# A change to a kernel

A Trainium2 kernel in raw Bass. Each change is traced through the code before it is run; then its result is given, and at the end why.

## The inputs

From the reference program:

~~~python
kernel_name = 'mk_cond_seq_d2_seqx_r8_b96f96'
~~~

The reference program's inputs, by name, type and shape:

~~~text
x: float32 [2, 512, 144]
cond_1152: float32 [2, 144]
L0_cond_ln1_w: float32 [144]
L0_cond_ln1_b: float32 [144]
L0_cond_wq: float32 [144, 144]
L0_cond_wk: float32 [144, 144]
L0_cond_wv: float32 [144, 144]
L0_cond_wo: float32 [144, 144]
L0_cond_wo_b: float32 [144]
L0_cond_ln2_w: float32 [144]
L0_cond_ln2_b: float32 [144]
L0_cond_fc1_w: float32 [144, 576]
L0_cond_fc1_b: float32 [576]
L0_cond_fc2_w: float32 [576, 144]
L0_cond_fc2_b: float32 [144]
L0_cond_ada_w: float32 [144, 864]
L0_cond_ada_b: float32 [864]
L1_cond_w_adaln: float32 [144, 864]
L1_cond_b_adaln: float32 [864]
L1_cond_w_qkv: float32 [144, 432]
L1_cond_b_qkv: float32 [432]
L1_cond_w_proj: float32 [144, 144]
L1_cond_b_proj: float32 [144]
L1_cond_w_gate: float32 [144, 4]
L1_cond_w1: float32 [4, 144, 576]
L1_cond_b1: float32 [4, 576]
L1_cond_w2: float32 [4, 576, 144]
L1_cond_b2: float32 [4, 144]
~~~

## The kernel

This version passes the check below. Parts that the changes do not touch are left out, as marked.

~~~python
import concourse.bass as bass
from concourse import mybir
from contextlib import ExitStack
fp32 = mybir.dt.float32
bf16 = mybir.dt.bfloat16
ALU = mybir.AluOpType
ACT = mybir.ActivationFunctionType
AX = mybir.AxisListType
P = 128
B, S, D = 2, 512, 144
T = S // P
C = B * T
NH, HD = 16, 9
G4 = 4
NHG = NH // G4
NPAIR = B * NH // 2
DT = D - P
NPART = 6
TR_ = NPART * DT
TB_ = TR_ + 3
HID = 4 * D
E = 4
NM0 = -(-HID // P)
NM1 = E * HID // P
PW = 64
MXC = NPART * HD
NN = 2 * D + 2 * TR_
NG = 4 * D
NA = 4 * NN + NG
EPS = (1e-5, 1e-6)
Q_PART = ((0, 1, 2), (3, 4), (5,))
K_PART = ((0, 3, 5), (1, 4), (2,))
def two_blocks(nc, x, cond_t, consts, ada, rows, wqkv, w_tails, wo, w1, we_tails, w2, out):
    ctx = ExitStack()
    with ctx:
        def sb(name, shape, dt=fp32):
            return ctx.enter_context(nc.sbuf_tensor(name, shape, dt))
        def sem(name):
            return ctx.enter_context(nc.semaphore(name))
        A_PROB, A_KT, A_QT, A_QK = 0, 16384, 16384 + 8192, 16384 + 8192 + 4096
        arena = sb("arena", [P, A_QK + 8192])
        def f32(off, n):
            return arena[:, off:off + n]
        def b16(off, n):
            return arena[:, off:off + n].bitcast(bf16)
# ... lines 46 to 76 left out
        NW = 2 * 3 * D + HID + E
        w_src = f32(A_QT, NW)
        NS = NW - 3 * D
# ... lines 80 to 83 left out
        NE = E * HID
# ... lines 85 to 94 left out
        X = sb("X", [P, C, D])
# ... lines 96 to 107 left out
        NC_ = (P, 4, 4, 4, NM0 + NM1, E)
# ... lines 109 to 136 left out
        ps = ctx.enter_context(nc.psum_tensor("ps", [P, 8, 512], fp32))
        psb = [ps[:, n, :].bitcast(bf16) for n in range(8)]
        TRB, PVB = 7, 6
        NAMES = """x_in0 x_in1 cond_in consts_in ada1_in adat_in adag_in adar_in gb_in wo_in w2d_in wq_in wt_in
        wt2_in w1d_in et_in one_v ones_h wt_p
        we_in out_done id_b silu_a silu_v mod_mm mod_v cb_v gate_mm gates_v gated kt_zero qk_pad vs_pad
        wt_v et_v half_set ln_stats ln_aggr ln_ve ln_y ln_z ln_zt ln_ht ln_r
        qkv_mm qkv_ev xb o_tr oT_ev oTt_ev proj_mm x_new fc1_mm gelu fc2_mm lg_mm route ln_tail gates_a bias2 moe_mm
        moe_acc fin""".split()
        s = {n: sem(n) for n in NAMES}
        AT = """st ex sm mx nstep tq tk evq evk pv oev ot on vs spv spa spp qz""".split()
        a = [{n: sem(f"{n}{l}") for n in AT} for l in range(2)]
        block = ctx.enter_context(nc.Block())
        def pos(i, k):
            q, r = divmod(k, 4)
            hg = i + q
            return min(max(hg, 0), NHG - 1) if isinstance(i, int) else hg, r // 2, r % 2
        LOOP0, LOOPN = 4, 8
        def halves(eng, half, start):
            for h in range(start, LOOP0):
                half(0, h, True)
            with eng.Fori(0, LOOPN // 4) as i:
                for k in range(LOOP0, LOOP0 + 4):
                    half(i, k, False)
            for h in range(LOOP0 + LOOPN, NPAIR):
                half(0, h, True)
        def has(i, k, peeled, lo=0):
            return not peeled or lo <= 4 * i + k < NPAIR
        @block.sync
        def _(sp):
# ... lines 167 to 183 left out
            sp.dma_start(e_src[0:TR_, :], we_tails).then_inc(s["et_in"], 16)
            sp.wait_ge(a[1]["tq"], NPAIR)
            sp.dma_start(w1e, w1[0:P, HID:HID + NE]).then_inc(s["we_in"], 16)
            sp.dma_start(w2e, w2[HID:HID + NE, :].rearrange("(m p) d -> p m d", p=P)).then_inc(s["we_in"], 16)
# ... lines 188 to 192 left out
        def split_pool(pool, l, hg, b):
            for kq, where in ((0, Q_PART), (1, K_PART)):
                v = qkv[:, b * T:(b + 1) * T, bass.ds(kq * D + hg * (G4 * HD), G4 * HD)]
                v4 = v.rearrange("p t (h d) -> p t h d", h=G4)
                r = spg[:, kq]
                r4 = r.rearrange("p t (h d) -> p t h d", h=G4)
                def put(g):
                    return qk[:, kq, b, :, bass.ds(hg * G4, G4), g * HD:(g + 1) * HD]
                yield v4, r4, put, where
        @block.gpsimd
        def _(pool):
            def rstd(n, b):
                pool.wait_ge(s["ln_ve"], 2 * n + b + 1)
                pool.tensor_tensor(ln4[:, 1, b, :], ln4[:, 0, b, :], minus_half[:, :], ALU.pow).then_inc(s["ln_y"], 1)
# ... lines 207 to 221 left out
            def fold_gates():
                pool.wait_ge(s["gates_a"], 3)
                pool.wait_ge(s["wo_in"], 32)
                pool.wait_ge(s["gb_in"], 16)
                for b in range(B):
                    for l in range(2):
                        pool.tensor_tensor(wog_m[:, b, l, :], wog_m[:, 1, l, :], graw[:, 2 * l, b, :], ALU.mult).then_inc(s["gated"], 1)
                        pool.tensor_tensor(wog_t[:, b, l, :], wog_t[:, 1, l, :], graw[0:DT, 2 * l, b, :], ALU.mult).then_inc(s["gated"], 1)
                for b in range(B):
                    for n, sec in enumerate((0, 2, 1)):
                        pool.tensor_tensor(gbias[:, b, n, :], gbias[:, 1, n, :], graw[:, sec, b, :], ALU.mult).then_inc(s["gated"], 1)
                pool.wait_ge(s["gated"], 14)
            def fold_fc2():
                pool.wait_ge(s["w2d_in"], 32)
                for b in range(B):
                    for m in range(NM0):
                        r = P if m < NM0 - 1 else HID - P * (NM0 - 1)
                        pool.tensor_tensor(w2g[0:r, b, m, :], w2g[0:r, 1, m, :], graw[0:r, 1, b, :], ALU.mult).then_inc(s["gated"], 1)
            def add_bias(n):
                for c in range(C):
                    pool.tensor_tensor(X[:, c, :], X[:, c, :], gbias[:, c // T, n, :], ALU.add).then_inc(s["xb"], 1)
            for l in range(2):
                q = a[l]
                def stage_v(i, u, first):
                    if not first:
                        pool.wait_ge(q["pv"], 8 * i + 4 * u - 4)
                    v = qkv[:, u * T:(u + 1) * T, bass.ds(2 * D + i * (G4 * HD), G4 * HD)]
                    pool.tensor_copy(vS[:, u, :, :, 1:1 + HD], v.rearrange("p t (h d) -> p t h d", h=G4)).then_inc(q["vs"], 1)
# ... lines 250 to 264 left out
                def round_of(i):
                    for u in range(B):
                        split_group(i, u, 2 * i + (u - 2))
                        stage_v(i - 1, u, False)
                for u in range(B):
                    pool.wait_ge(s["qkv_ev"], 8 * l + 4 * u + 4)
                    split_group(1, u, u)
                    stage_v(0, u, True)
                with pool.Fori(2, NHG) as i:
                    round_of(i)
# ... lines 275 to 295 left out
        def _(act):
# ... lines 297 to 301 left out
            def modulate(n, b):
                if n == 0:
                    act.wait_ge(s["mod_v"], 6)
                elif n == 1:
                    act.wait_ge(s["mod_v"], MODV)
                act.wait_ge(s["ln_zt"], 4 * n + 2 * b + 1)
                act.activation(hT[:, b, :], ps[:, b, :], ACT.Identity,
                               scale=ab_m[:, n // 2, n % 2, 0, b:b + 1],
                               bias=ab_m[:, n // 2, n % 2, 1, b:b + 1]).then_inc(s["ln_ht"], 1)
                act.wait_ge(s["ln_zt"], 4 * n + 2 * b + 2)
                for d in (t_a, t_h):
                    act.activation(d[0:TR_, b, :], ps[0:TR_, 2 + b, :], ACT.Identity,
                                   scale=ab_t[:, n // 2, n % 2, 0, b:b + 1],
                                   bias=ab_t[:, n // 2, n % 2, 1, b:b + 1]).then_inc(s["ln_tail"], 1)
            act.wait_ge(s["wt_in"], 16)
            act.activation(w_a[0:TR_, 0:3 * D], w_src[0:TR_, 0:3 * D], ACT.Copy).then_inc(s["wt_p"], 1)
            for l in range(2):
# ... lines 319 to 325 left out
                def copies(b, kq, where):
                    v4 = qkv[:, b * T:(b + 1) * T, kq * D:kq * D + G4 * HD].rearrange("p t (h d) -> p t h d", h=G4)
                    act.wait_ge(s["qkv_ev"], 8 * l + 4 * b + 4)
                    for g in where[0][1:]:
                        act.activation(qk[:, kq, b, :, 0:G4, g * HD:(g + 1) * HD], v4, ACT.Copy).then_inc(q["spa"], 1)
                    act.wait_ge(q["spv"], 8 * b + 4 * kq + 2)
                    g = where[1][1]
                    act.activation(qk[:, kq, b, :, 0:G4, g * HD:(g + 1) * HD],
                                   spl[:, kq].rearrange("p t (h d) -> p t h d", h=G4), ACT.Copy).then_inc(q["spa"], 1)
                def projected(lo, hi):
                    for c in range(lo, hi):
                        act.wait_ge(s["qkv_mm"], 8 * l + c + 1)
                        act.activation(qkv[:, c, :], ps[:, QKV_BANK[c], 0:3 * D], ACT.Copy).then_inc(s["qkv_ev"], 1)
                def outputs_out(g):
                    act.wait_ge(q["pv"], 4 * g + 4)
                    act.activation(oS[:, :], ps[:, PVB, :], ACT.Copy).then_inc(q["oev"], 1)
                def half(i, k, peeled):
                    hg, b, pp = pos(i, k)
                    for j in range(T):
                        if has(i, k, peeled):
                            if j == 0 and not (peeled and 4 * i + k < 4):
                                act.wait_ge(q["pv"], 8 * i + 2 * (k - pp) - 4)
                            act.wait_ge(q["st"], 16 * i + 4 * k + j + 1)
                            act.activation(prob[:, b, 2 * pp:2 * pp + 2, j, :], ps[:, 2 * (j % 2):2 * (j % 2) + 2, :],
                                           ACT.Exp, scale=1.0 / 3.0).then_inc(q["ex"], 1)
                        if j == 0 and k % 2 == 0 and (not peeled or 4 <= 4 * i + k):
                            outputs_out(2 * i + (k - 4) // 2)
                        if j == 0 and peeled and k == NPAIR - 1:
                            outputs_out(6)
                        if j == 0 and has(i, k + 3, peeled):
                            hg3, b3, p3 = pos(i, k + 3)
                            act.wait_ge(q["tk"], 4 * i + k + 4)
                            if l == 0 and peeled and k == -3:
                                act.wait_ge(s["kt_zero"], 2)
                                act.wait_ge(s["wt_v"], 4)
                            for hh in range(2):
                                act.activation(kT[64 * hh:64 * hh + 64, b3, bass.ds(4 * hg3 + 2 * p3 + hh, 1), :],
                                               psb[TRB][64 * hh:64 * hh + 64, 0:S].rearrange("p (a s) -> p a s", a=1),
                                               ACT.Copy).then_inc(q["evk"], 1)
                            act.activation(qT[:, b3, bass.ds(2 * hg3 + p3, 1), :],
                                           psb[TRB][:, S:2 * S].rearrange("p (a s) -> p a s", a=1),
                                           ACT.Copy).then_inc(q["evk"], 1)
                projected(0, T)
                copies(0, 0, Q_PART)
                copies(0, 1, K_PART)
                half(0, -3, True)
                if l == 1:
                    modulate(2, 1)
                half(0, -2, True)
                projected(T, C)
                copies(1, 0, Q_PART)
                copies(1, 1, K_PART)
                half(0, -1, True)
                if l == 0:
                    for n in range(3):
                        w = min(3, 8 - 3 * n) * D
                        act.wait_ge(s["gate_mm"], min(3 * n + 3, 8))
                        to = (we_tail[:, :].bitcast(fp32)[:, n * w:(n + 1) * w] if n < 2 else
                              g_last[:, :, :].rearrange("p b d -> p (b d)"))
                        act.activation(to, ps[:, GATE_BANK[n], 0:w], ACT.Copy).then_inc(s["gates_a"], 1)
                halves(act, half, 0)
                outputs_out(7)
                for b in range(B):
                    act.wait_ge(s["o_tr"], 4 * l + 2 * b + 1)
                    act.activation(oT[:, b, :], ps[:, b, :], ACT.Copy).then_inc(s["oT_ev"], 1)
                act.wait_ge(s["o_tr"], 4 * l + 4)
                act.activation(oTt[0:DT, 1, :], ps[0:DT, 3, :], ACT.Copy).then_inc(s["oTt_ev"], 1)
                modulate(2 * l + 1, 0)
                if l == 0:
                    for n in range(B * NM0):
                        b, m = divmod(n, NM0)
                        r = P if m < NM0 - 1 else HID - P * (NM0 - 1)
                        act.wait_ge(s["fc1_mm"], n + 1)
                        act.activation(hm0[0:r, b, m, :], ps[0:r, 4 + n % 4, :], ACT.Gelu, bias=b1c[0:r, m:m + 1]).then_inc(s["gelu"], 1)
                        if n == NM0 - 1:
                            modulate(1, 1)
                else:
                    for n in range(B * NM1):
                        b, m = divmod(n, NM1)
# ... lines 405 to 413 left out
        def _(v):
            def parts_of_weights(src, ta, tb, tc, dst, name, at, rows=TR_):
                v.tensor_copy(ta, src).then_inc(s[name], 1)
                v.wait_ge(s[name], at + 1)
                v.scalar_tensor_tensor(tb, ta, pick[0:rows, 2:3], src, ALU.mult, ALU.add).then_inc(s[name], 1)
                v.wait_ge(s[name], at + 2)
                v.tensor_copy(tc, tb).then_inc(s[name], 1)
                v.wait_ge(s[name], at + 3)
                v.scalar_tensor_tensor(dst, tc, pick[0:rows, 3:4], tb, ALU.mult, ALU.add).then_inc(s[name], 1)
            def silu():
                v.wait_ge(s["silu_a"], 2)
                v.tensor_scalar(c_m[:, 2, :], c_m[:, 1, :], 1.0, None, ALU.add).then_inc(s["silu_v"], 1)
                v.tensor_scalar(c_t[0:DT, 2, :], c_t[0:DT, 1, :], 1.0, None, ALU.add).then_inc(s["silu_v"], 1)
                v.wait_ge(s["silu_v"], 2)
                v.reciprocal(c_m[:, 3, :], c_m[:, 2, :]).then_inc(s["silu_v"], 1)
                v.reciprocal(c_t[0:DT, 3, :], c_t[0:DT, 2, :]).then_inc(s["silu_v"], 1)
                v.wait_ge(s["silu_v"], 4)
                v.wait_ge(s["one_v"], 1)
                v.tensor_tensor(c_m[:, 4, :], c_m[:, 0, :], c_m[:, 3, :], ALU.mult).then_inc(s["silu_v"], 1)
                v.tensor_tensor(c_t[0:DT, 4, :], c_t[0:DT, 0, :], c_t[0:DT, 3, :], ALU.mult).then_inc(s["silu_v"], 1)
            def stats(n, b):
                for t in range(T):
                    if n == 0:
                        v.wait_ge(s[f"x_in{b}"], 16)
                    else:
                        v.wait_ge(s["x_new"], 8 * (n - 1) + b * T + t + 1)
                    v.bn_stats(st6[:, b, t, :], X[:, b * T + t, :]).then_inc(s["ln_stats"], 1)
                for t in range(T):
                    v.wait_ge(s["ln_stats"], 8 * n + 4 * b + t + 1)
                    v.bn_aggr(mv[:, b, t, :], st6[:, b, t, :]).then_inc(s["ln_aggr"], 1)
                v.wait_ge(s["ln_aggr"], 8 * n + 4 * b + 4)
                v.tensor_scalar(ln4[:, 0, b, :], mv[:, b, :, 1], EPS[n // 2], None, ALU.add).then_inc(s["ln_ve"], 1)
            def normalise(n, b):
                v.wait_ge(s["ln_y"], 2 * n + b + 1)
                for t in range(T):
                    v.tensor_scalar(z[:, b, t, 0:P], X[:, b * T + t, 0:P], mv[:, b, t, 0:1], ln4[:, 1, b, t:t + 1],
                                    ALU.subtract, ALU.mult).then_inc(s["ln_z"], 1)
                for t in range(T):
                    v.tensor_scalar(z[:, b, t, P:P + TR_].rearrange("p (g d) -> p g d", g=NPART),
                                    X[:, b * T + t, P:D].rearrange("p (g d) -> p g d", g=1).to_broadcast([P, NPART, DT]),
                                    mv[:, b, t, 0:1], ln4[:, 1, b, t:t + 1],
                                    ALU.subtract, ALU.mult).then_inc(s["ln_z"], 1)
            def tails(n, b):
                at = 6 * n + 3 * b
                v.wait_ge(s["ln_tail"], 4 * n + 2 * b + 2)
                v.scalar_tensor_tensor(t_b[0:TR_, b, :], t_a[0:TR_, b, :], pick[0:TR_, 0:1], t_h[0:TR_, b, :],
                                       ALU.mult, ALU.add).then_inc(s["ln_r"], 1)
                v.wait_ge(s["ln_r"], at + 1)
                v.tensor_copy(t_c[0:TR_, b, :], t_b[0:TR_, b, :]).then_inc(s["ln_r"], 1)
                v.wait_ge(s["ln_r"], at + 2)
                v.scalar_tensor_tensor(hR[0:TR_, b, :], t_c[0:TR_, b, :], pick[0:TR_, 1:2], t_b[0:TR_, b, :],
                                       ALU.mult, ALU.add).then_inc(s["ln_r"], 1)
            def modulation0(n, at):
                halves_ = ((sc1_m, ab_m, cm, 0, P), (sc1_t, ab_t, ct, 16, TR_))
                bank = 4 if n == 0 else 7
                for sc, ab, col, o, r in halves_:
                    v.tensor_scalar(sc[:, n, :], ps[0:r, bank, o + (2 * n + 1) * B:o + (2 * n + 2) * B], 1.0, None, ALU.add).then_inc(s["mod_v"], 1)
                v.wait_ge(s["mod_v"], at + 2)
                for sc, ab, col, o, r in halves_:
                    v.tensor_scalar(ab[:, 0, n, 0, :], sc[:, n, :], col[0:r, 2 * n:2 * n + 1], None, ALU.mult).then_inc(s["mod_v"], 1)
                    v.scalar_tensor_tensor(ab[:, 0, n, 1, :], sc[:, n, :], col[0:r, 2 * n + 1:2 * n + 2],
                                           ps[0:r, bank, o + 2 * n * B:o + (2 * n + 1) * B], ALU.mult, ALU.add).then_inc(s["mod_v"], 1)
            def modulation1():
                for ab, o, r in ((ab_m, 0, P), (ab_t, 16, TR_)):
                    cols = ps[0:r, 3, o + 4 * B:o + 8 * B].rearrange("p (n m b) -> p n m b", n=2, m=2)
                    v.tensor_scalar(ab[:, 1, :, 0, :], cols[:, :, 1, :], 1.0, None, ALU.add).then_inc(s["mod_v"], 1)
                    v.tensor_copy(ab[:, 1, :, 1, :], cols[:, :, 0, :]).then_inc(s["mod_v"], 1)
            def split_tails(at, lo, hi):
                cs, n = slice(lo, hi), hi - lo
                parts_of_weights(w_src[0:TB_, cs], w_a[0:TB_, 0:n], w_b[0:TB_, 0:n], w_c[0:TB_, 0:n], w_tail[0:TB_, cs], "wt_v", at, TB_)
# ... lines 484 to 500 left out
            for l in range(2):
                q = a[l]
                if l == 0:
                    tails(0, 0)
                    tails(0, 1)
                    v.wait_ge(s["mod_mm"], 2)
                    modulation0(1, 6)
# ... lines 508 to 513 left out
                    v.tensor_copy(cb_t[0:DT + 1], c_t[:, 4, :].rearrange("p (b o) -> p b o", o=1).to_broadcast([DT + 1, B, P])).then_inc(s["cb_v"], 1)
                def first_group(b):
                    v.wait_ge(s["qkv_ev"], 8 * l + 4 * b + 4)
                    for kq, where in ((0, Q_PART), (1, K_PART)):
                        at = 8 * b + 4 * kq
                        v4 = qkv[:, b * T:(b + 1) * T, kq * D:kq * D + G4 * HD].rearrange("p t (h d) -> p t h d", h=G4)
                        r4 = spl[:, kq].rearrange("p t (h d) -> p t h d", h=G4)
                        def put(g):
                            return qk[:, kq, b, :, 0:G4, g * HD:(g + 1) * HD]
                        v.tensor_copy(put(where[0][0]), v4).then_inc(q["spv"], 1)
                        v.wait_ge(q["spv"], at + 1)
                        if b == 1:
                            v.wait_ge(q["spa"], 3 * (kq + 1))
                        v.tensor_tensor(r4, v4, put(where[0][0]), ALU.subtract).then_inc(q["spv"], 1)
                        v.wait_ge(q["spv"], at + 2)
                        v.tensor_copy(put(where[1][0]), r4).then_inc(q["spv"], 1)
                        v.wait_ge(q["spv"], at + 3)
                        v.tensor_tensor(put(where[2][0]), r4, put(where[1][0]), ALU.subtract).then_inc(q["spv"], 1)
                def over_sum(g):
                    v.wait_ge(q["ot"], g + 1)
                    v.reciprocal(rc[:, :, :], ps[:, TRB, :].rearrange("p (t h c) -> p t h c", t=T, h=G4)[:, :, :, 0]).then_inc(q["on"], 1)
                def scaled(g, hg, b):
                    v.wait_ge(q["on"], 2 * g + 1)
                    v.tensor_tensor(o_tok[:, b * T:(b + 1) * T, bass.ds(hg * (G4 * HD), G4 * HD)].rearrange("p t (h d) -> p t h d", h=G4),
                                    ps[:, TRB, :].rearrange("p (t h c) -> p t h c", t=T, h=G4)[:, :, :, 1:1 + HD],
                                    rc[:, :, :].rearrange("p t (h o) -> p t h o", o=1).to_broadcast([P, T, G4, HD]),
                                    ALU.mult).then_inc(q["on"], 1)
                def half(i, k, peeled):
                    n4 = 4 * i + k
                    hg1, b1, p1 = pos(i, k + 1)
                    qm = qk[:, 0, b1, :, bass.ds(4 * hg1 + 2 * p1, 2), :]
                    m1 = mx[:, (k + 1) % 2]
                    do_q = has(i, k + 1, peeled)
                    at = 16 * i + 4 * (k + 1)
                    do_o = k % 2 == 1 and (not peeled or 5 <= n4 < NPAIR - 1)
                    if do_o:
                        over_sum(2 * i + (k - 5) // 2)
                    for n in range(8):
                        if has(i, k + 2, peeled):
                            v.wait_ge(q["sm"], 32 * i + 8 * (k + 2) + n + 1)
                            v.reduce_max(mx[:, k % 2, n // 2, n % 2:n % 2 + 1], ps[:, 4 + n % 2, :], AX.X).then_inc(q["mx"], 1)
                        if l == 1 and peeled and k == -2 and n == 3:
                            tails(2, 1)
                        if do_o and n == 0:
                            scaled(2 * i + (k - 5) // 2, *pos(i, k - 5)[0:2])
                        if do_q and n == 0:
                            v.wait_ge(q["mx"], 32 * i + 8 * (k + 1) + 8)
                            v.tensor_scalar(qm[:, :, :, MXC], m1, -1.0, None, ALU.mult).then_inc(q["nstep"], 1)
                        if do_q and n == 1:
                            v.wait_ge(q["nstep"], at + 1)
                            v.scalar_tensor_tensor(nmx[:, :, :], m1, -1.0, qm[:, :, :, MXC], ALU.mult, ALU.subtract).then_inc(q["nstep"], 1)
                        if do_q and n == 2:
                            v.wait_ge(q["nstep"], at + 2)
                            v.tensor_copy(qm[:, :, :, MXC + 1], nmx[:, :, :]).then_inc(q["nstep"], 1)
                        if do_q and n == 3:
                            v.wait_ge(q["nstep"], at + 3)
                            v.tensor_tensor(qm[:, :, :, MXC + 2], nmx[:, :, :], qm[:, :, :, MXC + 1], ALU.subtract).then_inc(q["nstep"], 1)
                        if do_q and n == 5:
                            v.wait_ge(q["tq"], n4 + 2)
                            v.tensor_copy(qT[:, b1, bass.ds(2 * hg1 + p1, 1), :],
                                          psb[TRB][:, 0:S].rearrange("p (a s) -> p a s", a=1)).then_inc(q["evq"], 1)
                    if peeled and n4 >= NPAIR - 2:
                        g = n4 - NPAIR + 7
                        over_sum(g)
                        scaled(g, g // 2, g % 2)
                first_group(0)
                half(0, -3, True)
                half(0, -2, True)
                first_group(1)
                if l == 0:
                    v.wait_ge(s["mod_mm"], 3)
                    modulation1()
                def projected(b):
                    for c in range(b * T, (b + 1) * T):
                        v.wait_ge(s["proj_mm"], 8 * l + c + 1)
                        v.wait_ge(s["xb"], 16 * l + c + 1)
                        v.tensor_tensor(X[:, c, :], ps[:, 4 + 2 * b + c % 2, 0:D], X[:, c, :], ALU.add).then_inc(s["x_new"], 1)
                halves(v, half, -1)
                v.wait_ge(s["o_tr"], 4 * l + 2)
                v.tensor_copy(oTt[0:DT, 0, :], ps[0:DT, 2, :]).then_inc(s["oTt_ev"], 1)
                over_sum(7)
                scaled(7, 3, 1)
                n = 2 * l + 1
                projected(0)
                stats(n, 0)
                projected(1)
                normalise(n, 0)
                stats(n, 1)
                tails(n, 0)
                normalise(n, 1)
                tails(n, 1)
                if l == 0:
                    def expert_tails(lo, hi):
                        for e in range(lo, hi):
                            cs = slice(e * HID, (e + 1) * HID)
                            if e:
                                v.wait_ge(s["et_v"], 4 * e)
                            parts_of_weights(e_src[0:TR_, cs], e_a[0:TR_], e_b[0:TR_], e_c[0:TR_], we_tail[0:TR_, cs], "et_v", 4 * e)
                    def mlp_out(b):
                        for c in range(b * T, (b + 1) * T):
                            v.wait_ge(s["fc2_mm"], c + 1)
                            v.wait_ge(s["xb"], 8 + c + 1)
                            v.tensor_tensor(X[:, c, :], ps[:, b + 2 * (c % 2), 0:D], X[:, c, :], ALU.add).then_inc(s["x_new"], 1)
                    v.wait_ge(s["et_in"], 16)
                    v.wait_ge(s["gated"], GATED)
                    expert_tails(0, 3)
                    mlp_out(0)
                    stats(2, 0)
                    expert_tails(3, E)
                    normalise(2, 0)
                    tails(2, 0)
                    mlp_out(1)
                    stats(2, 1)
                    normalise(2, 1)
            v.memset(below[:, :, :], 0.0).then_inc(s["bias2"], 1)
            for e in range(1, E):
                v.wait_ge(s["bias2"], e)
                v.memset(below[:, e, 0:e], 1.0).then_inc(s["bias2"], 1)
            v.wait_ge(s["lg_mm"], 1)
            v.tensor_copy(lg[:, :, :], ps[:, 0, 0:C * E].rearrange("p (c e) -> p c e", c=C)).then_inc(s["route"], 1)
            v.wait_ge(s["route"], 1)
            v.reduce_max(sm[:, 0, :], lg[:, :, :], AX.X).then_inc(s["moe_acc"], 1)
            v.wait_ge(s["moe_acc"], 1)
            v.tensor_tensor(lw[:, :, :], lg[:, :, :], sm[:, 0, :].rearrange("p (c o) -> p c o", o=1).to_broadcast([P, C, E]),
                            ALU.subtract).then_inc(s["route"], 1)
            r = 1
            def chain(ins):
                nonlocal r
                ins.then_inc(s["moe_acc"], 1)
                r += 1
                v.wait_ge(s["moe_acc"], r)
            v.wait_ge(s["bias2"], E)
# ... lines 646 to 661 left out
            for e in range(E):
                for c in range(C):
                    if e == 0:
                        v.tensor_scalar(acc[:, c, :], b2_row[:, 0, :], cw[:, c, 0:1], None, ALU.mult).then_inc(s["bias2"], 1)
                    else:
                        v.wait_ge(s["bias2"], E + (e - 1) * C + c + 1)
                        v.scalar_tensor_tensor(acc[:, c, :], b2_row[:, e, :], cw[:, c, e:e + 1], acc[:, c, :],
# ... lines 669 to 683 left out
        def _(pe):
            mm = nc.tensor.matmul
            def columns(l, n):
                bank = (4, 7, 3, 3)[2 * l + n]
                o = 0 if (l, n) == (0, 0) else NG + (2 * l + n) * NN
                for m in range(2):
                    at = (4 * l + 2 * n + m) * B
                    cs = slice(o + m * D, o + m * D + P)
                    mm(ps[:, bank, at:at + B], ada_m[:, cs], c_m[:, 4, :], start=True, stop=False)
                    mm(ps[:, bank, at:at + B], ada_t[0:DT + 1, cs], c_t[:, 4, :], start=False, stop=True)
                for m in range(2):
                    at = 16 + (4 * l + 2 * n + m) * B
                    cs = slice(o + 2 * D + m * TR_, o + 2 * D + (m + 1) * TR_)
                    mm(ps[0:TR_, bank, at:at + B], ada_m[:, cs], c_m[:, 4, :], start=True, stop=False)
                    last = mm(ps[0:TR_, bank, at:at + B], ada_t[0:DT + 1, cs], c_t[:, 4, :], start=False, stop=True)
                return last
            pe.wait_ge(s["ada1_in"], 16)
            pe.wait_ge(s["adat_in"], 16)
            pe.wait_ge(s["silu_v"], 6)
            columns(0, 0).then_inc(s["mod_mm"], 1)
            def gate_rows(lo, hi):
                pe.wait_ge(s["cb_v"], 2)
                pe.wait_ge(s["adag_in"], 16)
                for n in range(lo, hi):
                    g, b = divmod(n, B)
                    cs = slice(NN + g * D, NN + (g + 1) * D)
                    to = ps[:, GATE_BANK[n // 3], (n % 3) * D:(n % 3 + 1) * D]
                    mm(to, cb_m[:, b, :], ada_m[:, cs], start=True, stop=False)
                    last = mm(to, cb_t[0:DT + 1, b, :], ada_t[0:DT + 1, cs], start=False, stop=True)
                last.then_inc(s["gate_mm"], hi - lo)
            def transpose_z(n, b):
                pe.wait_ge(s["ln_z"], 16 * n + 8 * b + 4)
                if n == 0:
                    pe.wait_ge(s["consts_in"], 16)
                for t in range(T):
                    last = pe.transpose(ps[:, b, t * P:(t + 1) * P], z[:, b, t, 0:P], idf[:, :])
                last.then_inc(s["ln_zt"], 1)
                pe.wait_ge(s["ln_z"], 16 * n + 8 * b + 8)
                for t in range(T):
                    last = pe.transpose(ps[0:TR_, 2 + b, t * P:(t + 1) * P], z[:, b, t, P:P + TR_], idf[:, :])
                last.then_inc(s["ln_zt"], 1)
            def normed(n, b):
                pe.wait_ge(s["ln_ht"], 2 * n + b + 1)
                pe.wait_ge(s["ln_r"], 3 * (2 * n + b + 1))
            for l in range(2):
                q = a[l]
                if l == 0:
                    transpose_z(0, 0)
                    transpose_z(0, 1)
                    pe.wait_ge(s["adar_in"], 16)
                    columns(0, 1).then_inc(s["mod_mm"], 1)
                    pe.wait_ge(s["wq_in"], 16)
                    pe.wait_ge(s["wt_p"], 4)
                    pe.wait_ge(s["mod_v"], 6)
                else:
                    pe.wait_ge(s["gelu"], B * NM0)
                    pe.wait_ge(s["ones_h"], 1)
                def project(lo, hi):
                    kr = TB_ if l else TR_
                    for c in range(lo, hi):
                        b, t = divmod(c, T)
                        normed(2 * l, b)
                        if l == 0 and c == 3:
                            pe.wait_ge(s["mod_v"], 12)
                        if c >= T:
                            pe.wait_ge(s["qkv_ev"], 8 * l + max(4, c - 1))
                        to = ps[:, QKV_BANK[c], 0:3 * D]
                        mm(to, hT[:, b, t * P:(t + 1) * P], wq_m[:, l, :], start=True, stop=False)
                        mm(to, hR[0:kr, b, t * P:(t + 1) * P],
                           w_tail[0:kr, 3 * D * l:3 * D * (l + 1)], start=False, stop=True).then_inc(s["qkv_mm"], 1)
                project(0, T)
                if l == 0:
                    normed(0, 1)
                    columns(1, 0)
                    columns(1, 1).then_inc(s["mod_mm"], 1)
                else:
                    transpose_z(2, 1)
                def ready_kq(i, k, peeled):
                    n3 = 4 * i + k + 3
                    if not has(i, k + 3, peeled):
                        return
                    if not (peeled and n3 == 0):
                        pe.wait_ge(q["evk"], 12 * i + 3 * (k + 3))
                    if not (peeled and n3 < 3):
                        pe.wait_ge(q["evq"], 4 * i + k + 1)
                    if k % 2 == 1 and (not peeled or n3 >= 8):
                        pe.wait_ge(q["on"], 4 * i + 2 * ((k - 3) // 2))
                    if peeled and n3 < 4:
                        b3 = n3 // 2
                        pe.wait_ge(q["spv"], 8 * b3 + 8)
                        pe.wait_ge(q["spa"], 6 * b3 + 6)
                        if l == 1:
                            pe.wait_ge(q["qz"], 1)
                        else:
                            pe.wait_ge(s["qk_pad"], 2)
                        pe.wait_ge(s["qkv_ev"], 8 * l + 4 * b3 + 4)
                        pe.wait_ge(s["id_b"], 1)
                    else:
                        pe.wait_ge(q["spp"], 14 * (2 * i + (k + 3) // 2 - 1))
                def ready_max(i, k, peeled):
                    if not has(i, k + 1, peeled):
                        return
                    pe.wait_ge(q["nstep"], 16 * i + 4 * (k + 1) + 4)
                    if peeled and k % 2 == 1 and k + 3 >= NPAIR:
                        pe.wait_ge(q["on"], 2 * ((k - 3) // 2))
                    pe.wait_ge(q["evk"], min(12 * i + 3 * (k + 4), 3 * NPAIR) if peeled else 12 * i + 3 * (k + 4))
                def outputs_to_tokens(g):
                    last_ = isinstance(g, int) and g >= 5
                    pe.wait_ge(q["evq"], NPAIR if last_ else 2 * g + 6)
                    if last_:
                        pe.wait_ge(q["on"], 2 * g)
                    pe.wait_ge(q["oev"], g + 1)
                    for t in range(T):
                        last = pe.transpose(ps[:, TRB, t * P:(t + 1) * P], oS[:, t * P:(t + 1) * P], idf[:, :])
                    last.then_inc(q["ot"], 1)
                def head_outputs(m, g, u):
                    c, h0 = m // 2, (m % 2) * (S // 2)
                    if m == 0:
                        pe.wait_ge(q["vs"], g + 1)
                        if isinstance(g, int):
                            if l == 0:
                                pe.wait_ge(s["vs_pad"], 2)
                        if not (isinstance(g, int) and g == 0):
                            pe.wait_ge(q["oev"], g)
                    if m % 2 == 0:
                        pe.wait_ge(q["ex"], 8 * g + 5 + c)
                    for h in range(G4):
                        last = mm(ps[32 * h:32 * h + 32, PVB, h0:h0 + S // 2], vS[:, u, c, h, :],
                                  prob[:, u, h, c, h0:h0 + S // 2], start=(m == 0), stop=(c == T - 1),
                                  tile_position=(0, 32 * h), skip_group_check=True)
                    if m % 2:
                        last.then_inc(q["pv"], 1)
                def half(i, k, peeled):
                    n4 = 4 * i + k
                    hg, b, pp = pos(i, k)
                    hg1, b1, p1 = pos(i, k + 1)
                    hg2, b2, p2 = pos(i, k + 2)
                    hg3, b3, p3 = pos(i, k + 3)
                    odd = k % 2 == 1
                    def score_for_max(j, hh):
                        n = 2 * j + hh
                        if not (peeled and n4 == -2 and n < 2):
                            pe.wait_ge(q["mx"], 32 * i + 8 * (k + 2) + n - 1)
                        mm(ps[:, 4 + hh, :], qT[:, b2, bass.ds(2 * hg2 + p2, 1), j * P:(j + 1) * P],
                           kT[:, b2, bass.ds(4 * hg2 + 2 * p2 + hh, 1), :], start=True, stop=True).then_inc(q["sm"], 1)
                    def transposes_kq():
                        if has(i, k + 3, peeled):
                            if not has(i, k + 2 * odd, peeled):
                                ready_kq(i, k, peeled)
                            for w, kq in ((0, 1), (1, 0)):
                                for t in range(T):
                                    last = pe.transpose(psb[TRB][:, w * S + t * P:w * S + (t + 1) * P],
                                                        qk[:, kq, b3, t, bass.ds(4 * hg3 + 2 * p3, 2), :], idb[:, :])
                            last.then_inc(q["tk"], 1)
                    for j in range(T):
                        if has(i, k + 2, peeled):
                            if j == 0:
                                pe.wait_ge(q["evk"], 12 * i + 3 * (k + 3))
                            score_for_max(j, 0)
                        if has(i, k, peeled):
                            if j == 0:
                                pe.wait_ge(q["evq"], n4 + 1)
                                if l == 0 and peeled and k == 0:
                                    pe.wait_ge(s["gates_a"], 3)
                                    pe.wait_ge(s["mod_v"], MODV)
                            if not (peeled and n4 == 0 and j < 2):
                                pe.wait_ge(q["ex"], 16 * i + 4 * k + j - 1)
                            for hh in range(2):
                                if j == 0 and hh == 1 and not odd:
                                    ready_kq(i, k, peeled)
                                last = mm(ps[:, 2 * (j % 2) + hh, :],
                                          kT[:, b, bass.ds(4 * hg + 2 * pp + hh, 1), j * P:(j + 1) * P],
                                          qT[:, b, bass.ds(2 * hg + pp, 1), :], start=True, stop=True)
                            last.then_inc(q["st"], 1)
                        if j == 0 and not odd:
                            transposes_kq()
                        if l == 0 and peeled and k in (-2, -1):
                            gate_rows(4 * (k + 2) + j, 4 * (k + 2) + j + 1)
                        if peeled and k == -2 and j >= 2:
                            project(2 * j, 2 * j + 2)
                        if has(i, k + 2, peeled):
                            if j == 0 and odd:
                                ready_kq(i, k, peeled)
                            if j == 2:
                                ready_max(i, k, peeled)
                            score_for_max(j, 1)
                        if peeled and k >= NPAIR - 2:
                            if j == 3 and k == NPAIR - 2:
                                outputs_to_tokens(5)
                            if j == 2 and k == NPAIR - 1:
                                outputs_to_tokens(6)
                            for m in LAST_PIECES[k - NPAIR + 2][j]:
                                head_outputs(m, k - NPAIR + 8, k % 2)
                        elif 4 * odd + j and (not peeled or n4 >= 2 + odd):
                            sl = 4 * odd + j
                            g = 2 * i + (k - 2 - odd) // 2
                            u = ((k - 2 - odd) // 2) % 2
                            for m in ((6, 7) if sl == 7 else (sl - 1,)):
                                head_outputs(m, g, u)
                        if j == 0 and odd:
                            transposes_kq()
                        if j == 2 and has(i, k + 1, peeled):
                            if not has(i, k + 2, peeled):
                                ready_max(i, k, peeled)
                            for t in range(T):
                                last = pe.transpose(psb[TRB][:, t * P:(t + 1) * P],
                                                    qk[:, 0, b1, t, bass.ds(4 * hg1 + 2 * p1, 2), :], idb[:, :])
                            last.then_inc(q["tq"], 1)
                        if j == 3 and not odd and (not peeled or 4 <= n4 < NPAIR - 2):
                            outputs_to_tokens(2 * i + (k - 4) // 2)
                def transpose_heads(b):
                    if b == 0:
                        pe.wait_ge(q["ex"], 4 * NPAIR)
                    pe.wait_ge(q["on"], 14 + 2 * b)
                    for t in range(T):
                        last = pe.transpose(ps[:, b, t * P:(t + 1) * P], o_tok[:, b * T + t, 0:P], idf[:, :])
                    last.then_inc(s["o_tr"], 1)
                    for t in range(T):
                        last = pe.transpose(ps[0:DT, 2 + b, t * P:(t + 1) * P], o_tok[:, b * T + t, P:D], idf[:, :])
                    last.then_inc(s["o_tr"], 1)
                def project_heads(b):
                    pe.wait_ge(s["oT_ev"], 2 * l + b + 1)
                    pe.wait_ge(s["oTt_ev"], 2 * l + b + 1)
                    for c in range(b * T, (b + 1) * T):
                        t = c % T
                        if t >= 2:
                            pe.wait_ge(s["x_new"], 16 * l + c - 1)
                        to = ps[:, 4 + 2 * b + c % 2, 0:D]
                        mm(to, oT[:, b, t * P:(t + 1) * P], wog_m[:, b, l, :], start=True, stop=False)
                        mm(to, oTt[0:DT, b, t * P:(t + 1) * P], wog_t[:, b, l, :],
                           start=False, stop=True).then_inc(s["proj_mm"], 1)
                half(0, -3, True)
                halves(pe, half, -2)
                head_outputs(6, 7, 1)
                head_outputs(7, 7, 1)
# ... lines 919 to 925 left out
                if l == 0:
                    pe.wait_ge(s["w1d_in"], 16)
                    pe.wait_ge(s["wt_v"], 4)
                    def mlp_up(b):
                        normed(1, b)
                        if b == 0:
                            pe.wait_ge(s["x_new"], 8)
                        for m in range(NM0):
                            n = b * NM0 + m
                            r = P if m < NM0 - 1 else HID - P * (NM0 - 1)
                            if n >= 4:
                                pe.wait_ge(s["gelu"], n - 3)
                            mm(ps[0:r, 4 + n % 4, :], w1d[:, m * P:m * P + r], hT[:, b, :], start=True, stop=False)
                            mm(ps[0:r, 4 + n % 4, :], w_tail[0:TR_, 6 * D + m * P:6 * D + m * P + r], hR[0:TR_, b, :],
                               start=False, stop=True).then_inc(s["fc1_mm"], 1)
                    def mlp_down(b):
                        pe.wait_ge(s["gated"], GATED)
                        normed(1, b)
                        for c in range(b * T, (b + 1) * T):
# ... lines 945 to 947 left out
                            for m in range(NM0):
                                r = P if m < NM0 - 1 else HID - P * (NM0 - 1)
                                if t == 0:
                                    pe.wait_ge(s["gelu"], NM0 * b + m + 1)
# ... lines 952 to 959 left out
                    mlp_down(1)
                else:
                    pe.wait_ge(s["we_in"], 48)
                    pe.wait_ge(s["et_v"], 4 * E)
                    pe.wait_ge(s["x_new"], 24)
                    def up(b, lo, hi):
                        for m in range(lo, hi):
                            n = b * NM1 + m
                            normed(3, b)
                            if n >= 4:
                                pe.wait_ge(s["gelu"], B * NM0 + n - 3)
                            mm(ps[:, 4 + n % 4, :], w1e[:, m * P:(m + 1) * P], hT[:, b, :], start=True, stop=False)
                            mm(ps[:, 4 + n % 4, :], we_tail[0:TR_, m * P:(m + 1) * P], hR[0:TR_, b, :],
                               start=False, stop=True).then_inc(s["fc1_mm"], 1)
                    def gate_logits():
                        for c in range(C):
                            b, t = divmod(c, T)
                            mm(ps[:, 0, c * E:(c + 1) * E], hT[:, b, t * P:(t + 1) * P], gate_m[:, :], start=True, stop=False)
                            last = mm(ps[:, 0, c * E:(c + 1) * E], hR[0:TR_, b, t * P:(t + 1) * P],
                                      w_tail[0:TR_, 6 * D + HID:NW], start=False, stop=True)
                        last.then_inc(s["lg_mm"], 1)
                    def down(b):
                        for c in range(b * T, (b + 1) * T):
                            t = c % T
                            for e in range(E):
                                if c >= 1:
                                    pe.wait_ge(s["moe_acc"], ROUTE + (c - 1) * E + e + 1)
                                else:
                                    pe.wait_ge(s["route"], 1)
                                lo, hi = e * HID, (e + 1) * HID
                                while lo < hi:
                                    m, r0 = divmod(lo, P)
                                    r1 = min(P, r0 + hi - lo)
                                    pe.wait_ge(s["gelu"], B * NM0 + b * NM1 + m + 1)
                                    last = mm(ps[:, e, 0:D],
# ... lines 995 to 1007 left out
GATED = 8 + 6 + 2 * NM0
UP0 = 2
QKV_BANK = (4, 5, 6, 7, 6, 1, 6, 1)
GATE_BANK = (0, 2, 1)
LAST_PIECES = (((), (0, 1), (2, 3, 4), (5, 6, 7)), ((), (0, 1), (2, 3), (4, 5)))
MODV = 16
ROUTE = 1 + 3 * E + 7
_INS = ["x", "cond_t", "consts", "ada", "rows", "wqkv", "w_tails", "wo", "w1", "we_tails", "w2"]
def _lay_out(i):
# ... lines 1017 to 1019 left out
    def tail(w):
        return np.tile(w[P:D], (NPART, 1))
# ... lines 1022 to 1025 left out
    for w in ada:
        for lo in (0, 3):
            norms += [w[:, lo * D:(lo + 2) * D]] + [np.tile(w[:, m * D + P:(m + 1) * D], (1, NPART)) for m in (lo, lo + 1)]
# ... lines 1029 to 1062 left out
def kernel(**inputs):
# ... lines 1064 to 1070 left out
    for name in _INS:
        arr = _np.ascontiguousarray(laid[name])
        arrays[f"in_{name}"] = arr
        args.append(nc.dram_tensor(f"in_{name}", arr.shape, _mybir.dt.from_np(arr.dtype), kind="ExternalInput").ap())
    args.append(nc.dram_tensor("out_0", (B * S, D), _mybir.dt.float32, kind="ExternalOutput").ap())
# ... lines 1076 to 1079 left out
~~~

## The check

Each version is built for the chip and then run in the instruction-level simulator with its race detector on. The run must end, and the outputs must be finite and agree with the reference within bounds. A version can fail by a data race, a semaphore race, a deadlock, NaN or inf, wrong values, a read of memory that it has not written, or a refusal by the build. The simulator fills memory that was never written with NaN and refuses most reads of bytes that still belong to an earlier tile. The race detector takes semaphore waits and drains, with what follows from them, as order. Queue order serves between TensorE's matmuls and transposes, except in the row-tile case below; on another engine it does not order a compute instruction's write after an earlier compute instruction's read, whatever the distance. It also counts as data races, when nothing orders them, two engines on one PSUM bank and 32-partition quadrant, reads included; two matmuls from different row tiles of one tiling mode into one bank and quadrant; and two Pool instructions in which different Q7 cores both read or both write the same 16 partitions, the cores being counted from each operand's start partition. A wait on an engine's compute instruction covers its earlier compute instructions. Most reads of SBUF or PSUM bytes last written under another tensor's name are refused, padding included.

## Change 1, to the kernel above

~~~diff
--- before.py
+++ after.py
@@ -368,9 +368,9 @@
                 projected(0, T)
                 copies(0, 0, Q_PART)
                 copies(0, 1, K_PART)
-                half(0, -3, True)
                 if l == 1:
                     modulate(2, 1)
+                half(0, -3, True)
                 half(0, -2, True)
                 projected(T, C)
                 copies(1, 0, Q_PART)
@@ -552,8 +552,8 @@
                         if has(i, k + 2, peeled):
                             v.wait_ge(q["sm"], 32 * i + 8 * (k + 2) + n + 1)
                             v.reduce_max(mx[:, k % 2, n // 2, n % 2:n % 2 + 1], ps[:, 4 + n % 2, :], AX.X).then_inc(q["mx"], 1)
-                        if l == 1 and peeled and k == -2 and n == 3:
-                            tails(2, 1)
+                        if peeled and k == -1 and n == 3:
+                            first_group(1)
                         if do_o and n == 0:
                             scaled(2 * i + (k - 5) // 2, *pos(i, k - 5)[0:2])
                         if do_q and n == 0:
@@ -577,9 +577,10 @@
                         over_sum(g)
                         scaled(g, g // 2, g % 2)
                 first_group(0)
+                if l == 1:
+                    tails(2, 1)
                 half(0, -3, True)
                 half(0, -2, True)
-                first_group(1)
                 if l == 0:
                     v.wait_ge(s["mod_mm"], 3)
                     modulation1()
@@ -601,8 +602,9 @@
                 stats(n, 1)
                 tails(n, 0)
                 normalise(n, 1)
-                tails(n, 1)
-                if l == 0:
+                if l == 1:
+                    tails(3, 1)
+                else:
                     def expert_tails(lo, hi):
                         for e in range(lo, hi):
                             cs = slice(e * HID, (e + 1) * HID)
@@ -617,6 +619,7 @@
                     v.wait_ge(s["et_in"], 16)
                     v.wait_ge(s["gated"], GATED)
                     expert_tails(0, 3)
+                    tails(1, 1)
                     mlp_out(0)
                     stats(2, 0)
                     expert_tails(3, E)
@@ -786,7 +789,8 @@
                     pe.wait_ge(q["nstep"], 16 * i + 4 * (k + 1) + 4)
                     if peeled and k % 2 == 1 and k + 3 >= NPAIR:
                         pe.wait_ge(q["on"], 2 * ((k - 3) // 2))
-                    pe.wait_ge(q["evk"], min(12 * i + 3 * (k + 4), 3 * NPAIR) if peeled else 12 * i + 3 * (k + 4))
+                    n = 12 * i + 3 * (k + 4)
+                    pe.wait_ge(q["evk"], (6 if k == -1 else min(n, 3 * NPAIR)) if peeled else n)
                 def outputs_to_tokens(g):
                     last_ = isinstance(g, int) and g >= 5
                     pe.wait_ge(q["evq"], NPAIR if last_ else 2 * g + 6)
@@ -826,9 +830,10 @@
                             pe.wait_ge(q["mx"], 32 * i + 8 * (k + 2) + n - 1)
                         mm(ps[:, 4 + hh, :], qT[:, b2, bass.ds(2 * hg2 + p2, 1), j * P:(j + 1) * P],
                            kT[:, b2, bass.ds(4 * hg2 + 2 * p2 + hh, 1), :], start=True, stop=True).then_inc(q["sm"], 1)
+                    kq_at = 3 if peeled and k == -1 else 0
                     def transposes_kq():
                         if has(i, k + 3, peeled):
-                            if not has(i, k + 2 * odd, peeled):
+                            if not has(i, k + 2, peeled):
                                 ready_kq(i, k, peeled)
                             for w, kq in ((0, 1), (1, 0)):
                                 for t in range(T):
@@ -849,20 +854,16 @@
                             if not (peeled and n4 == 0 and j < 2):
                                 pe.wait_ge(q["ex"], 16 * i + 4 * k + j - 1)
                             for hh in range(2):
-                                if j == 0 and hh == 1 and not odd:
-                                    ready_kq(i, k, peeled)
                                 last = mm(ps[:, 2 * (j % 2) + hh, :],
                                           kT[:, b, bass.ds(4 * hg + 2 * pp + hh, 1), j * P:(j + 1) * P],
                                           qT[:, b, bass.ds(2 * hg + pp, 1), :], start=True, stop=True)
                             last.then_inc(q["st"], 1)
-                        if j == 0 and not odd:
-                            transposes_kq()
                         if l == 0 and peeled and k in (-2, -1):
                             gate_rows(4 * (k + 2) + j, 4 * (k + 2) + j + 1)
-                        if peeled and k == -2 and j >= 2:
-                            project(2 * j, 2 * j + 2)
+                        if peeled and k == -2 and j:
+                            project(*((4, 6), (6, 7), (7, 8))[j - 1])
                         if has(i, k + 2, peeled):
-                            if j == 0 and odd:
+                            if j == kq_at:
                                 ready_kq(i, k, peeled)
                             if j == 2:
                                 ready_max(i, k, peeled)
@@ -880,7 +881,7 @@
                             u = ((k - 2 - odd) // 2) % 2
                             for m in ((6, 7) if sl == 7 else (sl - 1,)):
                                 head_outputs(m, g, u)
-                        if j == 0 and odd:
+                        if j == kq_at:
                             transposes_kq()
                         if j == 2 and has(i, k + 1, peeled):
                             if not has(i, k + 2, peeled):
~~~

### Trace

1. The hunks in order.
- Act: `modulate(2, 1)` moves ahead of `half(0, -3)` (banks 1 and 3, `ln_ht`, `ln_tail`).
- Vector `half`: `tails(2, 1)` leaves k=-2, and `first_group(1)` enters k=-1 at n=3 (`spv`, `spl`, `qk`).
- Vector: `tails(2, 1)` now follows `first_group(0)`, and the old `first_group(1)` call goes.
- Vector: `tails(1, 1)` moves behind `expert_tails(0, 3)`; `tails(3, 1)` stays where it was.
- PE `ready_max`: the `evk` target becomes 6 for k=-1.
- PE: `kq_at` is 3 for peeled k=-1, else 0. It places `ready_kq` and `transposes_kq` (bank 7). The even-k calls also move later within j=0.
- PE: `project` for c=4..7 spreads over j=1..3 of k=-2 (banks 6 and 1).

2. Act hunk. `modulate(2, 1)` waits `ln_zt` 11 and 12. PE's `transpose_z(2, 1)` stands after `project(0, T)` and before its `half(0, -3)`. Act's `copies(0, ...)` need `spv` 2 and 6 from `first_group(0)`, which is first on Vector. `tails(2, 1)` then needs `ln_tail` 12, which `modulate(2, 1)` brings. There is no cycle here, and `ln_r` still goes 15 to 18.

3. Does `first_group(1)` inside k=-1 deadlock? It waits `qkv_ev` 8l+8. Act's `projected(T, C)` follows `half(0, -2)`, whose `tk` 2 comes from PE at k=-2, j=0. PE projects (4,6) at j=1, 6 at j=2 and 7 at j=3 of k=-2. Their waits are `qkv_ev` 8l+4, +4, +5 and +6, and Act supplies each from an earlier chunk. Inside `first_group(1)`, `spa` 3 and 6 are already met by batch 0. PE's `ready_max` at j=2 needs `nstep` 4, issued at n=3 after `first_group(1)`. Reduction n=3 needs `sm` 12, which PE reaches at j=1. The chain moves forward, so there is no deadlock.

4. `ready_kq` used to run at j=0 of k=-1; which waits travel with it to j=3? For n3 = 2, b3 = 1:
- `evk` 6
- `spv` 16
- `spa` 12
- `qk_pad` or `qz`
- `qkv_ev` 8l+8
- `id_b`

It has no `evq` wait, because `if not (peeled and n3 < 3)` skips it. The `qkv_ev` 8l+8 wait matters to anything PE issues before j=3 that writes a projection bank.

5. What writes a projection bank there? `gate_rows(4 * (k + 2) + j, ...)` at l=0, k=-1 covers n=4..7. `GATE_BANK = (0, 2, 1)`, so n=6 (j=2) and n=7 (j=3) write bank 1, columns 0:144 and 144:288. `QKV_BANK` puts c=5 and c=7 in bank 1, and Act reads columns 0:432 of it in `projected`. The write for n=6 must therefore follow Act's read of c=7, which is `qkv_ev` 8.

6. Does any remaining wait before `gate_rows(6, 7)` carry that order? PE's waits are these.
- `project(7, 8)` waited `qkv_ev` 6, which covers c=5 only.
- At k=-1, j=0, `evk` 6 comes from Act's `half(0, -2)`, ahead of its `projected(T, C)`.
- The scores up to n=4 wait `mx` 8+n-1, so at most 11.
- `gate_rows` waits only `cb_v` 2 and `adag_in` 16.

`mx` 11 is Vector's reduction n=2 of k=-1. Vector reaches it after `first_group(0)` (`qkv_ev` 4), the k=-3 and k=-2 halves, `mod_mm` 3 and `modulation1()`. The `qkv_ev` 8 wait in `first_group(1)` now comes later, at n=3. Its old place was before all of k=-1, so the transitive route is gone as well. `ready_max` and `ready_kq` come after the j=2 `gate_rows` line. Nothing orders Act's bank 1 read of c=7 against PE's matmul into bank 1. The Trainium skill's PSUM page says two engines on one bank and quadrant at once collide, reads by ScalarE included. Here the bytes overlap as well.

7. Bank 7 in the same half. At j=2 PE transposes q to `psb[TRB][:, 0:S]` and raises `tq` 1. Vector reads it at n=5 under `tq` 1, after reduction n=5. At j=3 `transposes_kq` rewrites `psb[TRB]`, both halves. Can PE know that Vector has read it? `score_for_max(3, 0)` waits `mx` 13 and `score_for_max(3, 1)` waits `mx` 14. `mx` 14 is reduction n=5, which stands just before the `qT` copy in the same trip. `ready_kq` lacks `evq`, and `spv` 16 is raised at n=3. So Vector's read of bank 7 and PE's transposes into it are also unordered, in both blocks. In the earlier order `transposes_kq` came at j=0, before the `tq` transposes, and `ready_max` with `evk` 9 separated the two. The new `evk` 6 fits the swap for Act's reads, but no `evq` 1 was added for Vector's.

8. Steady trips. For even k the `ready_kq` and `transposes_kq` calls now sit after the score matmuls, still at j=0. With `kq_at` 0, n3 ≥ 3 gives an `evq` wait of 4i+k+1. At k=0 that is `evq` 1, and at k=4, i=0 it is 5. Act's copy for k+3 waits `tk`, and `ready_max` at j=2 still needs `evk` 3(k+4). For k ≥ 6, `has(k+2)` and `has(k+3)` are both false. These stay ordered.

9. `tails(1, 1)` after `expert_tails(0, 3)`: `ln_r` still goes 9 to 12, before `tails(2, 0)` takes 12 to 15. `ln_tail` 8 comes from Act's `modulate(1, 1)` at n = NM0-1. `mlp_up(1)` needs `ln_r` 12. The addresses of `e_a`, `e_b`, `e_c` and the order of the `et_in` load are in left-out lines, so overlap there is not judged.

10. Weighing. No new operand shape appears, so no build refusal is indicated, and the wait chains traced finish. Two unordered PSUM pairs stand in printed lines. First met is `gate_rows` n=6 into bank 1 against Act's copy of c=7, in block 0. Then come the bank 7 transposes at k=-1, j=3 against Vector's `qT` copy. Wrong values might follow, but the missing order holds on every schedule. The forecast is a data race.

Verdict before the run: it fails with a data race (chance of passing: 4 in 100).

### Result

The version failed with a data race.

~~~text
PsumBankConflict: PSUM bank conflict (core 0): PE WRITE(ps) and the earlier Activation READ(ps) both use PSUM bank 1, partitions 0-31, and nothing orders them: the earlier instruction is Activation instruction #32 and engine PE is only synchronized with Activation instructions through #30.
Prior Instruction I-890 : ACT Activation wait:S[qkv_mm]>=8 out=[dt.float32@qkv_set+3024:[[3456, 128], [1, 432]]] in=[dt.float32@ps_set+512:[[4096, 128], [1, 432]], 0, 1, 0] func=ActivationFunctionType.Copy  update:S[qkv_ev]++1
Current Instruction I-3874 :  PE Matmult wait:S[adag_in]>=16 out=[dt.float32@ps_set+512:[[4096, 128], [1, 144]]] in=[dt.float32@arena_set+912:[[36864, 128], [1, 144]], dt.float32@arena_set+4992:[[36864, 128], [1, 128]]] start_tensor_calc=True stop_tensor_calc=False tile_size=(128, 128) tile_position=(0, 0) 
~~~

## Trying a fix

Steps 5 and 6: I-3874 is `gate_rows` n=6, writing 144 columns of bank 1; I-890 is Act's c=7 copy, reading 432 under `qkv_mm` 8. PE knows Activation only through #30, not #32. It needs `qkv_ev` 8; step 7's bank 7 pair needs `evq` 1.

~~~diff
--- before.py
+++ after.py
@@ -768,6 +768,6 @@
                     if not (peeled and n3 == 0):
                         pe.wait_ge(q["evk"], 12 * i + 3 * (k + 3))
-                    if not (peeled and n3 < 3):
-                        pe.wait_ge(q["evq"], 4 * i + k + 1)
+                    if not (peeled and n3 < 2):
+                        pe.wait_ge(q["evq"], max(1, 4 * i + k + 1) if peeled else 4 * i + k + 1)
                     if k % 2 == 1 and (not peeled or n3 >= 8):
                         pe.wait_ge(q["on"], 4 * i + 2 * ((k - 3) // 2))
@@ -860,4 +860,6 @@
                             last.then_inc(q["st"], 1)
                         if l == 0 and peeled and k in (-2, -1):
+                            if k == -1 and j == 2:
+                                pe.wait_ge(s["qkv_ev"], 8)
                             gate_rows(4 * (k + 2) + j, 4 * (k + 2) + j + 1)
                         if peeled and k == -2 and j:
~~~

`qkv_ev` 8 puts Act's last bank 1 read before gate row 6; its eight projections were issued in k=-2, so it can arrive. `evq` 1 puts Vector's `qT` copy before the j=3 transposes; that copy needs only `sm` 14 and `tq` 1, both issued by j=2. Neither wait closes a cycle. The main remaining risk is the moved `tails(1, 1)` together with the `et_in` load, whose surroundings are left out. Chance of passing: 83 in 100.

The patched version passed the check.

The patched version passes, so both waits are enough together; it was not run on a chip. `qkv_ev` 8 cures the bank 1 fault; no run tested `evq` 1 alone. The moves stay; only overlap at gate row 6 and the j=3 transposes goes. In the forecast, "its eight projections were issued in k=-2" is false: c=0..3 precede it. "needs only" is false: `first_group(1)` waits `qkv_ev` 8l+8 before that copy.

## Why change 1 failed

Accesses by two engines to the same PSUM bank and quadrant must be ordered; here PE's write had to follow Act's read. The check demands it, and the Trainium skill's PSUM page names the collision. Before the change, `ready_kq` at j=0 and Vector's earlier `first_group(1)` gave that order.

On a chip. The same order is missing: a collision error or wrong data could follow, and gate values could replace c=7's projection in columns 0:144. Whether the timing would meet is not known.

The trace in hindsight. The forecast was right, and steps 5 and 6 decided it. Step 7's bank 7 doubt was never reported by a run, since the check stopped earlier; the code supports it, and the patched version adds `evq` 1 for n3 = 2.

Step 8 is false: "For k ≥ 6, `has(k+2)` and `has(k+3)` are both false". NPAIR is 2 × 16 // 2 = 16, so in the peeled trips `has(k+3)` fails from k=13 and `has(k+2)` from k=14; in the loop both hold. Step 9 left the address overlap unjudged because it rested on left-out lines; the patched version's pass reported no fault there.

To carry over. When a wait is moved later on one engine, list every PSUM access that now issues before it, follow each bank table to the earlier accesses of that bank and quadrant by other engines, and check that some remaining wait, direct or through another engine, covers them.
